# A change to a kernel

A Trainium2 kernel in raw Bass. Each change is traced through the code before it is run; then its result is given, and at the end why.

## The inputs

From the reference program:

~~~python
kernel_name = 'mk_perceiver_d4_seqx_r8_7ef273'
~~~

The reference program's inputs, by name, type and shape:

~~~text
x: float32 [64, 32, 128]
ctx_1024: float32 [64, 257, 128]
L0_xattn_W1: float32 [128, 128]
L0_xattn_b1: float32 [128]
L0_xattn_W2: float32 [128, 128]
L0_xattn_b2: float32 [128]
L0_xattn_gamma: float32 [128]
L0_xattn_beta: float32 [128]
L0_attn_A_log: float32 [128, 16]
L0_attn_D_param: float32 [128]
L0_attn_W_delta: float32 [128, 128]
L0_attn_b_delta: float32 [128]
L0_attn_W_B: float32 [128, 16]
L0_attn_W_C: float32 [128, 16]
L0_attn_W_router: float32 [128, 4]
L0_attn_Wg: float32 [4, 128, 256]
L0_attn_Wu: float32 [4, 128, 256]
L0_attn_Wd: float32 [4, 256, 128]
L0_attn_wn_exp: float32 [4, 256]
L0_attn_norm_w: float32 [128]
L0_ffn_router_w: float32 [128, 4]
L0_ffn_router_b: float32 [4]
L0_ffn_wq: float32 [4, 128, 128]
L0_ffn_bq: float32 [4, 128]
L0_ffn_wk: float32 [4, 128, 128]
L0_ffn_bk: float32 [4, 128]
L0_ffn_wv: float32 [4, 128, 128]
L0_ffn_bv: float32 [4, 128]
L0_ffn_wo: float32 [4, 128, 128]
L0_ffn_bo: float32 [4, 128]
L1_xattn_edge_index: int32 [2, 16]
L1_xattn_Wq: float32 [128, 128]
L1_xattn_bq: float32 [128]
L1_xattn_Wk: float32 [128, 128]
L1_xattn_bk: float32 [128]
L1_xattn_Wv: float32 [128, 128]
L1_xattn_bv: float32 [128]
L1_attn_w_q: float32 [128, 128]
L1_attn_w_k: float32 [128, 128]
L1_attn_w_v: float32 [128, 128]
L1_attn_w_o: float32 [128, 128]
L1_ffn_w12: float32 [8, 256, 128]
L1_ffn_w3: float32 [8, 128, 128]
L1_ffn_shared_w1: float32 [512, 128]
L1_ffn_shared_w2: float32 [512, 128]
L1_ffn_shared_w3: float32 [128, 512]
L1_ffn_router_w: float32 [8, 128]
L1_ffn_expert_bias: float32 [8]
L2_xattn_hW: float32 [128, 128]
L2_xattn_hb: float32 [128]
L2_xattn_cW: float32 [128, 128]
L2_xattn_cb: float32 [128]
L2_xattn_qW: float32 [128, 128]
L2_xattn_qb: float32 [128]
L2_xattn_kW: float32 [128, 128]
L2_xattn_kb: float32 [128]
L2_xattn_vW: float32 [128, 128]
L2_xattn_vb: float32 [128]
L2_xattn_oW: float32 [128, 128]
L2_xattn_ob: float32 [128]
L2_attn_wq: float32 [128, 128]
L2_attn_bq: float32 [128]
L2_attn_wk: float32 [128, 128]
L2_attn_bk: float32 [128]
L2_attn_wv: float32 [128, 128]
L2_attn_bv: float32 [128]
L2_attn_wo: float32 [128, 128]
L2_attn_bo: float32 [128]
L2_ffn_gate_w: float32 [16, 128]
L2_ffn_w1: float32 [16, 128, 512]
L2_ffn_w2: float32 [16, 512, 128]
L3_xattn_ln1_g: float32 [128]
L3_xattn_ln1_b: float32 [128]
L3_xattn_ln2_g: float32 [128]
L3_xattn_ln2_b: float32 [128]
L3_xattn_Wq: float32 [128, 1024]
L3_xattn_Wkv: float32 [128, 2048]
L3_xattn_Wo: float32 [1024, 128]
L3_attn_w_qkvw: float32 [128, 512]
L3_attn_w_out: float32 [128, 128]
L3_ffn_ln1_g: float32 [128]
L3_ffn_ln1_b: float32 [128]
L3_ffn_ln2_g: float32 [128]
L3_ffn_ln2_b: float32 [128]
L3_ffn_Wq: float32 [128, 128]
L3_ffn_Wk: float32 [128, 128]
L3_ffn_Wv: float32 [128, 128]
L3_ffn_Wo: float32 [128, 128]
L3_ffn_Wg: float32 [128, 8]
L3_ffn_W1: float32 [8, 128, 512]
L3_ffn_b1: float32 [8, 512]
L3_ffn_W2: float32 [8, 512, 128]
L3_ffn_b2: float32 [8, 128]
~~~

## The kernel

This version passes the check below. Parts that the changes do not touch are left out, as marked.

~~~python
from contextlib import ExitStack
import numpy as np
import concourse.bass as bass
from concourse import mybir
F32 = mybir.dt.float32
BF16 = mybir.dt.bfloat16
I32 = mybir.dt.int32
ALU = mybir.AluOpType
ACT = mybir.ActivationFunctionType
AXX = mybir.AxisListType.X
P = 128
NB, S, D = 64, 32, 128
# ... lines 13 to 17 left out
U = 257
# ... lines 19 to 21 left out
NG = H // HG
# ... lines 23 to 38 left out
KIND = {"outsq": "square", "ffn_relu": "relu", "gelu": "relu", "expA": "soft", "soft_exp": "exp", "high": "parts",
# ... lines 40 to 44 left out
        "mean": "ms", "totals": "ms", "zero": "cleared", "ones_row": "cleared", "second_dve": "second",
# ... lines 46 to 73 left out
    def due(self, *events):
        out = {}
        for event in events:
            if event is None:
                continue
            name, key = event
            if any(isinstance(k, int) and k < 0 for k in (key if isinstance(key, tuple) else (key,))):
                continue
            sem, value = ("any", 1) if self.tally.dry else self.tally.at[event]
            if value > max(self.seen.get(sem, 0), out.get(sem, 0)):
                out[sem] = value
        if self.tally.dry:
            return []
        self.seen.update(out)
        return [(self.tally.sem(sem), value) for sem, value in out.items()]
class Region:
    def __init__(self, arena, lo, hi):
        self.arena, self.lo, self.at, self.hi = arena, lo, lo, hi
# ... lines 92 to 148 left out
        self.arena = arena = stack.enter_context(nc.sbuf_tensor("arena", [P, ARENA], F32))
        self.PS = stack.enter_context(nc.psum_tensor("PS", [P, 8, 512], F32))
        keep = Region(arena, 0, 7200)
        self.X, self.XN = keep.take(NT, D), keep.take(NT, D)
# ... lines 153 to 175 left out
def norm_stats_dve(e, T, tag, q, src, eps, small, ready=None, twice=False, by_act=False, key=None):
# ... lines 177 to 204 left out
def norm_apply_dve(e, T, tag, q, dst, src, small, gamma=None, beta=None, twice=False, key=None):
# ... lines 206 to 228 left out
def norm_dve(e, T, tag, dst, src, eps, small, ready=None, gamma=None, beta=None, twice=False):
# ... lines 230 to 241 left out
def norm_pool(e, T, g, tag, small, twice=False, qs=range(NQ)):
# ... lines 243 to 246 left out
    norm_pool(e, T, g, tag, small, qs=(q,))
# ... lines 248 to 272 left out
def cols_pe(e, T, g, tag, src, free, banks, ready=None, warm=(0, 0, 0, 0), qs=range(NQ)):
# ... lines 274 to 291 left out
def cols_act(e, T, g, tag, dst, banks, by_position=False, qs=range(0, NQ, 2)):
# ... lines 293 to 297 left out
def cols_dve(e, T, g, tag, dst, banks, by_position=False, qs=range(1, NQ, 2)):
# ... lines 299 to 303 left out
def lin_pe(e, T, g, tag, w_, src, free, banks, ready, qs=range(NQ)):
# ... lines 305 to 311 left out
def lin_act(e, T, g, tag, dst, banks, bias=None, qs=range(0, NQ, 2)):
# ... lines 313 to 321 left out
def lin_dve(e, T, g, tag, dst, banks, bias=None, qs=range(1, NQ, 2)):
# ... lines 323 to 406 left out
def rows_to_x_dve(e, T, g, tag, b, q, bias=None, tmp=None):
# ... lines 408 to 428 left out
        norm_pool(e, T, self.g, self.n, self.g.small, qs=(q,))
    def start_dve(self, e, T, by_position=False):
# ... lines 431 to 437 left out
    def start_pe(self, e, T, free, fill=None):
# ... lines 439 to 443 left out
        cols_pe(e, T, g, self.n, g.XN, free, range(4), warm=warm, qs=range(NQ - 1))
        if fill is not None:
            fill()
        cols_pe(e, T, g, self.n, g.XN, free, range(4), warm=warm, qs=(NQ - 1,))
    def start_act(self, e, T, by_position=False):
# ... lines 449 to 458 left out
class CrossAttention:
# ... lines 460 to 500 left out
    def pe(self, e, T, free, ready, more, steps, idle, first=None):
# ... lines 502 to 566 left out
    def act(self, e, T, more, steps, first=None):
# ... lines 568 to 599 left out
    def dve(self, e, T, more, steps):
        tag, PS = self.tag, self.g.PS
        def maxima(i):
            st = self.st[i % 4]
            for w in T.due(("x_scores", (tag, i)), ("x_out", (tag, i - 4))):
                e.wait_ge(*w)
            e.tensor_reduce(st[:, 0:1], PS[:, i % 3, 0:U], AXX, ALU.max).then_inc(*T.step())
            for w in T.due(T.prev()):
                e.wait_ge(*w)
            if self.shift is None:
                e.tensor_scalar(st[:, 1:2], st[:, 0:1], -self.scale, None, ALU.mult).then_inc(*T.done("x_negmax", (tag, i)))
                return
            shift = self.shift[:, i:i + 1]
            e.scalar_tensor_tensor(out=st[:, 4:5], in0=st[:, 0:1], scalar=self.scale, in1=shift, op0=ALU.mult,
                                   op1=ALU.add).then_inc(*T.step())
            for w in T.due(T.prev()):
                e.wait_ge(*w)
            e.tensor_tensor(st[:, 1:2], shift, st[:, 4:5], ALU.subtract).then_inc(*T.done("x_negmax", (tag, i)))
# ... lines 618 to 630 left out
        maxima(0)
        for i in range(steps):
            if i + 1 < NT:
                maxima(i + 1)
# ... lines 635 to 690 left out
        cols_act(e, T, g, 0, g.XT, self.COLS, qs=(0,))
# ... lines 692 to 774 left out
class L0Attn(Layer):
# ... lines 776 to 778 left out
    def __init__(self, g):
# ... lines 780 to 785 left out
        self.rest = [room.take(QW) for _ in range(2)]
# ... lines 787 to 818 left out
    def pe(self, e, T):
# ... lines 820 to 841 left out
        def hidden(n, f):
# ... lines 843 to 845 left out
            for b, what, name, after in two[::-1] if f else two:
                for w in T.due(free[b], ("a0_y", q)):
                    e.wait_ge(*w)
                e.matmul(PS[:, b, :], W[what][:, at:at + P], self.yT[:, cut(q)], start=True, stop=True).then_inc(*T.done(name, (n, f)))
# ... lines 850 to 912 left out
    def act(self, e, T):
# ... lines 914 to 919 left out
        def prepare(q, k):
            c, r = cut(q), self.rest[q % 2]
# ... lines 922 to 1039 left out
    def dve(self, e, T):
# ... lines 1041 to 1045 left out
        def prepare(q, k):
            c, r = cut(q), self.rest[q % 2]
# ... lines 1048 to 1202 left out
class HeadStream:
    BANK, WIDE = 5, S + HG
    def __init__(self, g, tag, room, parts, xT, scale, OT, block=None, softcap=None):
# ... lines 1206 to 1213 left out
        self.rest = [room.take(H) for _ in range(2)]
# ... lines 1215 to 1286 left out
    def dve(self, e, T, more):
# ... lines 1288 to 1298 left out
        def divide(m):
            rest, both = self.rest[m % 2], PS[:, 7, 0:NG * self.WIDE].rearrange("p (n w) -> p n w", n=NG)
            for w in T.due(("h_average", (tag, m))):
                e.wait_ge(*w)
            e.reciprocal(rest.rearrange("p (n h) -> p n h", n=NG), both[:, :, S:]).then_inc(*T.step())
            for w in T.due(T.prev(), ("h_back", (tag, m - 2))):
                e.wait_ge(*w)
            e.tensor_tensor(self.mean[m % 2].rearrange("p (n h d) -> p n h d", n=NG, h=HG),
                            both[:, :, 0:S].rearrange("p n (h d) -> p n h d", h=HG),
                            spread(rest.rearrange("p (n h) -> p n h", n=NG), [P, NG, HG, HD], 3),
# ... lines 1309 to 1362 left out
    def pool(self, e, T, more, first=None, then=None):
# ... lines 1364 to 2072 left out
        before = None
# ... lines 2074 to 2138 left out
        before = None
# ... lines 2140 to 2274 left out
        self.before = [room.take(NT, E), room.take(NT, E)]
# ... lines 2276 to 2349 left out
        self.after.free = free
# ... lines 2351 to 2413 left out
        before, other = self.before
# ... lines 2415 to 2469 left out
class L3Cross(Layer):
# ... lines 2471 to 2514 left out
    def own(self, what, count=1):
        at = {"eps": 8, "minus": 9, "mixed": 16}[what]
# ... lines 2517 to 2968 left out
class L3Attn(Layer):
# ... lines 2970 to 2973 left out
    PASSES_AT = {0: (("first", 0), ("second", 0)), 1: (("sums", 0), ("first", 1)), 2: (("second", 1), ("sums", 1)),
# ... lines 2975 to 2979 left out
    MAXIMA_AT, TOTAL_AT, MIX_AT = {2: 0, 3: 1, 5: 2, 11: 3}, {5: 0, 7: 1, 10: 2, 14: 3}, {8: 0, 9: 1, 12: 2, 16: 3}
# ... lines 2981 to 3037 left out
    def passes_at(self, n):
        for q in range(self.LAST):
            for what, u in self.PASSES_AT.get(n - 16 * q - self.START, ()):
                yield what, self.NU * q + u
    def rest(self, table):
# ... lines 3043 to 3046 left out
    def store(self, e, T, q, half=None):
# ... lines 3048 to 3060 left out
    def fetch(self, e, T, q, half=None):
# ... lines 3062 to 3169 left out
        e.activation(self.a(U), self.a(U), ACT.Exp, scale=float(2 ** -0.5)).then_inc(*T.done("m3_exp", U))
    def step_act(self, e, T, n):
        for U in self.unit_at(n, self.EXP_AT):
# ... lines 3173 to 3178 left out
    def act(self, e, T):
# ... lines 3180 to 3182 left out
            for w in T.due(("m3_back_turned", q)):
                e.wait_ge(*w)
            e.copy(self.yT[q], PS[:, b, :]).then_inc(*T.done("m3_yT", q))
        for q in range(2):
            turned_back(q, q)
        self.apply_act(e, T, NT - 1)
        self.turned_act(e, T, NT - 1, 2)
        for k in (0, 2):
            self.features_act(e, T, self.LAST, k, 4 + k)
        for u in self.rest(self.EXP_AT):
            self.exp_act(e, T, self.unit(u))
        for u in range(self.NE):
            banks = PS[:, 4 * u:4 * u + 4, :]
            for w in T.due(("m3_less", u)):
                e.wait_ge(*w)
            e.activation(self.ex[u].rearrange("p j g -> p (j g)").rearrange("p (b n) -> p b n", b=4), banks, ACT.Exp,
                         scale=float(2 ** -0.5)).then_inc(*T.done("m3_exp", ("end", u)))
            if u == 0:
                e.activation(banks, banks, ACT.Exp, scale=float(2 ** -0.5)).then_inc(*T.done("m3_exp_again", u))
        for q in range(2, NQ):
            turned_back(q, q - 2)
    def pass_pool(self, e, T, what, U):
        NU = self.NU
        q = U // NU
        features = [("m3_z_act", (q, k)) for k in range(4)]
        a, b = self.a(U), self.b(U)
        a4, b4 = self.by_four(a), self.by_four(b)
        if what == "first":
            for w in T.due(*features, ("m3_mixed", U - 3)):
                e.wait_ge(*w)
            e.tensor_tensor(a4, spread(self.of(U, 0, 0), self.wide, 3), spread(self.of(U, 1, 0), self.wide, 2),
                            ALU.mult).then_inc(*T.done("m3_first", U))
        if what == "second":
            for w in T.due(*features, ("m3_mixed", U - 3)):
                e.wait_ge(*w)
            e.tensor_tensor(b4, spread(self.of(U, 0, 1), self.wide, 3), spread(self.of(U, 1, 1), self.wide, 2),
                            ALU.mult).then_inc(*T.done("m3_second_pool", U))
        if what == "sums":
            for w in T.due(("m3_first", U), ("m3_second_pool", U)):
                e.wait_ge(*w)
            e.tensor_tensor(a, a, b, ALU.add).then_inc(*T.done("m3_sums", U))
        if what == "less":
            x = self.least[:, U % NU, :].rearrange("p (j h) -> p j h", h=self.NP)
            for w in T.due(("m3_least", U), ("m3_sums", U)):
                e.wait_ge(*w)
            e.tensor_tensor(a4, a4, spread(x, self.wide, 3), ALU.subtract).then_inc(*T.done("m3_less_pool", U))
        if what == "weigh":
            for w in T.due(("m3_exp", U), ("m3_sums", U)):
                e.wait_ge(*w)
            e.tensor_tensor(b4, a4, spread(self.of(U, 2, 1), self.wide, 2), ALU.mult).then_inc(*T.done("m3_weighed", (U, 0)))
        if what == "weigh_more":
            for w in T.due(("m3_total", U), ("m3_weighed", (U, 0))):
                e.wait_ge(*w)
            e.tensor_tensor(a4, a4, spread(self.of(U, 2, 0), self.wide, 2), ALU.mult).then_inc(*T.done("m3_weighed", (U, 1)))
    def root_pool(self, e, T, t):
        g = self.g
        root_pool(e, T, g, g.small[:, t, 7:8], ("m3", t), ("norm_var", ("m3", t)))
        for w in T.due(("norm_root", ("m3", t))):
            e.wait_ge(*w)
        e.tensor_tensor(g.small[:, t, 1:2], g.small[:, t, 0:1], g.small[:, t, 7:8], ALU.mult).then_inc(*T.done("norm_shift", ("m3", t)))
    def step_pool(self, e, T, n):
        for what, U in self.passes_at(n):
            self.pass_pool(e, T, what, U)
        t = self.stats_at(n)
        if t is not None:
            self.root_pool(e, T, t)
    def pool(self, e, T):
        fence_before(e, T, self.n)
        features = [("m3_z_act", (self.LAST, 2)), ("m3_z_dve", (self.LAST, 3))]
        rest = [(what, self.unit(u)) for several in self.rest(self.PASSES_AT) for what, u in several]
        def products(u):
            for w in T.due(*features):
                e.wait_ge(*w)
            e.tensor_tensor(self.pa[u].rearrange("p j (h g) -> p j h g", g=self.NP), spread(self.at_end(u, 0, 0), self.wide_end, 3),
                            spread(self.at_end(u, 1, 0), self.wide_end, 2), ALU.mult).then_inc(*T.done("m3_first", ("end", u)))
        def weighed(u):
            for w in T.due(("m3_exp", ("end", u))):
                e.wait_ge(*w)
            for f in range(1 + u):
                m = e.tensor_tensor(self.by_four(self.vp[u][:, f, :]), self.ex[u].rearrange("p j (h g) -> p j h g", g=self.NP),
# ... lines 3263 to 3273 stand in the diff
        for q in range(self.LAST):
            self.after.begin_pool(e, T, q)
    def stats_dve(self, e, T, t):
        s, own = self.g.small[:, t, :], self.around.own
        for w in T.due(("k3_added", t)):
            e.wait_ge(*w)
        e.bn_stats(s[:, 0:6], self.g.X[:, t, :]).then_inc(*T.step())
        for w in T.due(T.prev()):
            e.wait_ge(*w)
        e.bn_aggr(s[:, 6:8], s[:, 0:6]).then_inc(*T.step())
        for w in T.due(T.prev()):
            e.wait_ge(*w)
        e.tensor_tensor(s[:, 0:1], own("minus"), s[:, 6:7], ALU.mult).then_inc(*T.step())
        e.tensor_tensor(s[:, 7:8], own("eps"), s[:, 7:8], ALU.add).then_inc(*T.done("norm_var", ("m3", t)))
    def maxima_dve(self, e, T, U):
        for w in T.due(("m3_sums", U), ("m3_less_pool", U - self.NU)):
            e.wait_ge(*w)
        e.tensor_reduce(self.least[:, U % self.NU, :], self.a(U).rearrange("p (r g) -> p r g", g=self.NP), AXX,
                        ALU.max).then_inc(*T.done("m3_least", U))
    def total_dve(self, e, T, U):
        total = self.total[:, U % self.NU, :]
        for w in T.due(("m3_exp", U)):
            e.wait_ge(*w)
        e.tensor_reduce(total, self.a(U).rearrange("p (r g) -> p r g", g=self.NP), AXX, ALU.add).then_inc(*T.done("m3_total", U))
    def mix_dve(self, e, T, U, sums):
        q, u = divmod(U, self.NU)
        n = self.JU * self.NP
        total, mixed = self.total[:, u, :], sums.rearrange("p (e r) -> p e r", e=2)
        e.reciprocal(total, total).then_inc(*T.step())
        for w in T.due(("m3_weighed", (U, 1)), ("m3_mixed", U - 1)):
            e.wait_ge(*w)
        e.tensor_reduce(sums, self.ab[U % 3].rearrange("p e (r g) -> p (e r) g", g=self.NP), AXX, ALU.add).then_inc(*T.step())
        for w in T.due(T.prev()):
            e.wait_ge(*w)
        e.tensor_tensor(mixed, mixed, spread(total, [P, 2, n], 1), ALU.mult).then_inc(*T.step())
        for w in T.due(T.prev(), (f"m3_back{q - 1}", (None, "out", 3, 1)) if q else None):
            e.wait_ge(*w)
        dst = self.o.rearrange("p h (j e) -> p e j h", e=2)[:, :, self.JU * u:self.JU * u + self.JU, :]
        for f in range(2):
            m = e.tensor_tensor(dst[:, f], mixed[:, f].rearrange("p (j h) -> p j h", h=self.NP), self.of(U, 3, f), ALU.mult)
        m.then_inc(*T.done("m3_mixed", U))
    def step_dve(self, e, T, n):
        for U in self.unit_at(n, self.MIX_AT):
            self.mix_dve(e, T, U, self.around.own("mixed", P))
        for U in self.unit_at(n, self.TOTAL_AT):
            self.total_dve(e, T, U)
        for U in self.unit_at(n, self.MAXIMA_AT):
            self.maxima_dve(e, T, U)
        t = self.stats_at(n)
        if t is not None:
            self.stats_dve(e, T, t)
    def dve(self, e, T):
        g, PS, NP, JE = self.g, self.g.PS, self.NP, self.JE
        fence_before(e, T, self.n)
        features = [("m3_z_act", (self.LAST, 2)), ("m3_z_dve", (self.LAST, 3))]
        def features_out(k):
            for w in T.due(("m3_z_out", (self.LAST, k)), ("m3_mixed", self.NU * (self.LAST - 2) + self.NU - 1)):
                e.wait_ge(*w)
            e.tensor_copy(self.z[self.LAST % 2][:, 4 * k:4 * k + 4, :], four(PS[:, 4 + k, :])).then_inc(*T.done("m3_z_dve", (self.LAST, k)))
        def products(u):
            for w in T.due(*features):
                e.wait_ge(*w)
            e.tensor_tensor(self.pb[u].rearrange("p j (h g) -> p j h g", g=NP), spread(self.at_end(u, 0, 1), self.wide_end, 3),
                            spread(self.at_end(u, 1, 1), self.wide_end, 2), ALU.mult).then_inc(*T.done("m3_second_dve", ("end", u)))
        def maxima(u):
            rows = PS[:, 4 * u:4 * u + 4, :].rearrange("p b (r g) -> p (b r) g", g=NP)
            for w in T.due(("m3_scores", u)):
                e.wait_ge(*w)
            e.tensor_reduce(self.least_end[:, u], rows, AXX, ALU.max, negate=True).then_inc(*T.done("m3_least", ("end", u)))
        def weigh(u):
            total = self.total_end[:, u]
            for w in T.due(("m3_exp", ("end", u))):
                e.wait_ge(*w)
            e.tensor_reduce(total, self.ex[u].rearrange("p j (h g) -> p (j h) g", h=NP), AXX, ALU.add).then_inc(*T.step())
            for w in T.due(T.prev()):
                e.wait_ge(*w)
            e.reciprocal(total, total).then_inc(*T.step())
            if u:
                return
            for w in T.due(("m3_exp_again", u)):
                e.wait_ge(*w)
            scores = PS[:, 4 * u:4 * u + 4, :].rearrange("p b (j h g) -> p (b j) h g", h=NP, g=NP)
            e.tensor_tensor(self.by_four(self.vp[u][:, 1, :]), scores, spread(self.at_end(u, 2, 1), self.wide_end, 2),
                            ALU.mult).then_inc(*T.step())
        def mix(u):
            total, mixed = self.total_end[:, u], PS[:, 4 * u, 0:2 * JE * NP]
            for w in T.due(("m3_weighed", ("end", u)), T.prev()):
                e.wait_ge(*w)
            e.tensor_reduce(mixed, self.vp[u].rearrange("p e (r g) -> p (e r) g", g=NP), AXX, ALU.add).then_inc(*T.step())
            mixed = mixed.rearrange("p (e r) -> p e r", e=2)
            for w in T.due(T.prev()):
                e.wait_ge(*w)
            e.tensor_tensor(mixed, mixed, spread(total, [P, 2, JE * NP], 1), ALU.mult).then_inc(*T.step())
            for w in T.due(T.prev(), (f"m3_back{self.LAST - 1}", (None, "out", 3, 1))):
                e.wait_ge(*w)
            dst = self.o.rearrange("p h (j e) -> p e j h", e=2)[:, :, JE * u:JE * u + JE, :]
            for f in range(2):
                m = e.tensor_tensor(dst[:, f], mixed[:, f].rearrange("p (j h) -> p j h", h=NP), self.at_end(u, 3, f), ALU.mult)
            m.then_inc(*T.done("m3_mixed", ("end", u)))
        def residual(q, b):
            x = self.rows_of(q)
            for w in T.due(("m3_rows", q)):
                e.wait_ge(*w)
            e.tensor_tensor(x, four(PS[:, b, :]), x, ALU.add).then_inc(*T.done("m3_added", q))
            for w in T.due(("m3_added", q)):
                e.wait_ge(*w)
            self.after.begin_dve(e, T, q)
        self.stats_dve(e, T, NT - 1)
        mixes, totals, maximas = ([self.unit(u) for u in self.rest(x)] for x in (self.MIX_AT, self.TOTAL_AT, self.MAXIMA_AT))
        self.total_dve(e, T, totals[0])
        self.maxima_dve(e, T, maximas[0])
        features_out(1)
# ... lines 3386 to 3398 stand in the diff
        mix(1)
        residual(2, 0)
        for q in range(NQ - 1):
            self.after.begin_rows_dve(e, T, q)
        residual(3, 1)
class L3Ffn(Layer):
    n, ends, E, F, K = 11, 12, 8, 512, 2
    ROW = D + 2
    TILES = (2 * NTOK - E) // P + E
    WIDTH = F + 4 * D + 4
    RING, SLOTS, LEAD = 8, 12, 5
    EARLY = NT * (D + 8)
    BANKS = (5, 5, 5), (5, 5, 5), (5, 5, 2), (3, 7, 3)
    def __init__(self, g):
        self.g = g
        E, W = self.E, g.W
        early = Region(g.arena, ARENA - self.EARLY, ARENA)
        self.small, self.hr = early.take(NT, 8), early.take(NT, D)
        room = Region(g.arena, g.MID_LO, ARENA - self.EARLY)
        self.qT, self.kT, self.OT = room.take(NTOK), room.take(NTOK), room.take(NTOK)
        self.heads = HeadStream(g, 11, room, [(self.qT, self.kT, lambda q: [lin("f3_q", q)], lambda q: [lin("f3_k", q)], W["f3_Wv"], None)],
                                g.XT, float(1.0 / np.sqrt(np.float32(HD))), self.OT)
        self.fill = room.take(NT, self.ROW)
        self.rows = [room.take(NT, self.ROW) for _ in range(2)]
        self.logits, self.probs = room.take(NT, E), room.take(NT, E)
        self.sel, self.key = [room.take(NT, E) for _ in range(2)], room.take(4, E)
        self.both = room.take(NT * E // 2).bitcast(BF16).rearrange("p (t e) -> p t e", e=E)
        self.run, self.runh = room.take(NT + 1, E), room.take(NT * E // 2).bitcast(BF16).rearrange("p (t e) -> p t e", e=E)
        self.upto, self.ones = room.take(P // 2).bitcast(BF16), room.take(P // 2).bitcast(BF16)
        self.top, self.first, self.place = [room.take(4) for _ in range(2)], room.take(4), room.take(4, E)
        self.ex, self.den, self.slotf = room.take(NT), room.take(4), room.take(4)
        self.slot = [room.take(NT).bitcast(I32) for _ in range(2)]
        self.count, self.tiles, self.end, self.skip = (room.take(1, parts=E) for _ in range(4))
        self.full, self.past = room.take(NT, parts=E), room.take(self.TILES, parts=E)
        self.listf, self.list = room.take(self.TILES, parts=1), room.take(self.TILES, parts=1).bitcast(I32)
        self.w = [room.take(self.WIDTH) for _ in range(self.RING)]
        self.x = [room.take(self.ROW) for _ in range(self.SLOTS)]
        self.xT, self.hT, self.y = [room.take(P) for _ in range(2)], [room.take(4, P) for _ in range(3)], [room.take(D) for _ in range(4)]
        self.wT = room.take(NTOK, parts=E)
        self.back = [ap.rearrange("p (t d) -> p t d", d=D) for ap in (self.qT, self.kT)]
    def begin_dve(self, e, T, q):
        norm_stats_dve(e, T, "f3_h", 0, self.g.X[:, q::NQ, :], 1e-5, self.small[:, q::NQ, :], twice=True, key=q)
    def begin_pool(self, e, T, q):
        root_pool(e, T, self.g, self.small[:, q::NQ, 0:2], ("f3_h", q), ("norm_var", ("f3_h", q)))
    def begin_rows_dve(self, e, T, q):
        W = self.g.W
        norm_apply_dve(e, T, "f3_h", 0, self.hr[:, q::NQ, :], self.g.X[:, q::NQ, :], self.small[:, q::NQ, :], W["f3_g1"], W["f3_b1"],
                       twice=True, key=q)
    def once(self, e, T, quarters):
        for q in quarters:
            for t in range(4 * q, 4 * q + 4):
                i = e.tensor_scalar(self.g.XN[:, t, :], self.g.X[:, t, :], self.small[:, t, 6:7], self.small[:, t, 0:1],
                                    ALU.subtract, ALU.mult)
            i.then_inc(*T.done("normed", (11, q)))
    def half(self, e, T):
        fence_before(e, T, self.n + 1)
    def since(self, m, n):
        x = self.heads.done(m - n)
        return x[1] if x is not None and x[1] < NQ - 1 else None
    def normed(self, q):
        return "normed", ("f3_m", q)
    def loaded(self, k):
        return f"f3_tile{k % self.SLOTS}", k
    def weighed(self, k):
        return f"f3_weights{k % self.RING}", k
    def sp(self, e, T):
        g, t, E = self.g, self.g.t, self.E
        lists = t["lists"].rearrange("(a p) w -> a p w", p=P)
        fence_before(e, T, self.n)
        for w in T.due(("f3_zero", 0)):
            e.wait_ge(*w)
        for x in range(E):
            e.dma_start(t["lists"][NTOK * x:NTOK * x + NTOK, :].rearrange("(p a) w -> p a w", p=P),
                        self.fill).then_inc(*T.done("f3_slots_in", x, 16))
        e.dma_start(lists[NT * E], self.fill[:, 0, :]).then_inc(*T.done("f3_slots_in", E, 16))
        def weights(k):
            for w in T.due(("f3_down", k - self.RING)):
                e.wait_ge(*w)
            at = e.value_load(self.list[0:1, k:k + 1], min_val=0, max_val=NT * E)
            x = g.nc.s_assert_within(at >> 4, 0, E)
# ... lines 3479 to 3544 left out
        for name, out, left, right, before in (("count", g.PS[0:E, 4, 0:1], self.run[:, NT, :], C["ones"][:, 0:1], ("f3_counts", NQ - 1)),
                                               ("end", g.PS[0:E, 4, 0:1], C["upto"][0:E, 0:E], self.tiles, ("f3_tiles", 0)),
                                               ("list", g.PS[0:1, 4, 0:self.TILES], self.skip, self.past, ("f3_past", 0))):
# ... lines 3548 to 4019 left out
~~~

## The check

Each version is built for the chip and then run in the instruction-level simulator with its race detector on. The run must end, and the outputs must be finite and agree with the reference within bounds. A version can fail by a data race, a semaphore race, a deadlock, NaN or inf, wrong values, a read of memory that it has not written, or a refusal by the build. The simulator fills memory that was never written with NaN and refuses most reads of bytes that still belong to an earlier tile.

## Change 1, to the kernel above

~~~diff
--- before.py
+++ after.py
@@ -3263,11 +3263,11 @@
                                     spread(self.at_end(u, 2, f), self.wide_end, 2), ALU.mult)
             m.then_inc(*T.done("m3_weighed", ("end", u)))
         self.root_pool(e, T, NT - 1)
-        for what, U in rest[:-2]:
+        for what, U in rest[:2]:
             self.pass_pool(e, T, what, U)
         products(0)
         products(1)
-        for what, U in rest[-2:]:
+        for what, U in rest[2:]:
             self.pass_pool(e, T, what, U)
         weighed(0)
         weighed(1)
@@ -3386,13 +3386,13 @@
         features_out(3)
         products(0)
         products(1)
-        self.total_dve(e, T, totals[1])
         for q in range(2):
             residual(q, q)
         self.mix_dve(e, T, mixes[0], self.mixed)
         maxima(0)
+        self.total_dve(e, T, totals[1])
+        maxima(1)
         self.mix_dve(e, T, mixes[1], self.mixed)
-        maxima(1)
         weigh(0)
         weigh(1)
         mix(0)
~~~

### Trace

1. Hunk by hunk.
- Pool, `rest[:-2]` → `rest[:2]`: only two leftover passes now run before `products(0)`, `products(1)`, which write `pa`.
- Pool, `rest[-2:]` → `rest[2:]`: the other leftover passes run after both products, before `weighed`.
- DVE: `self.total_dve(e, T, totals[1])` leaves its place before the residuals. It writes `total[:, U % NU, :]` and increments `m3_total`.
- DVE: it lands after `maxima(0)`, followed by `maxima(1)` (banks 4 to 7, `least_end[:, 1]`), then `mix_dve(mixes[1])`.

2. Which units remain? The three tables hold four units each, so NU = 4. The tail uses two mixes, two totals and one maximum, which fits leftovers from step 10 on: totals at 10 and 14 (units 2, 3), maximum at 11 (unit 3), mixes at 12 and 16 (units 2, 3). With LAST = 3 these are U = 10 and U = 11. `a`/`b` rotate over three slots: `ab[1]` for 10, `ab[2]` for 11.

3. Can the Pool split deadlock? Pool `products` waits on `("m3_z_dve", (self.LAST, 3))`, which DVE produces after `total_dve(10)` and `maxima_dve(11)`. Those need `m3_exp` 10 and `m3_sums` 11. If `sums` 11 stood in `rest[2:]`, there would be a cycle. The middle of `PASSES_AT` is left out. `first` for U = 11 needs `m3_mixed` 8 (step 8), and its maximum is at step 11, so `sums` near the start of the leftovers is natural, but this is not proved. No cycle follows from printed lines.

4. The later DVE waits: `mix_dve(10)` needs `m3_weighed` (10, 1). Pool reaches that after the products, and DVE has already issued its own features and products. `total_dve(11)` needs exp 11, hence Pool's `less` 11, hence `maxima_dve(11)`, issued early. Pool's `weigh_more` 11 needs `m3_total` 11, now issued after `maxima(0)` and before `mix_dve(11)`. No printed wait turns back on itself.

5. Does `maxima(1)` moved ahead of `mix_dve(11)` block? It waits `m3_scores` 1. The PE stream is left out. The scores take products from Pool and DVE, both issued earlier; `mix_dve(11)` writes `o` and `mixed`, not banks 4 to 7. No bank clash is introduced between these two DVE instructions.

6. Neighbours of the moved total. `total_dve(11)` ends with `e.tensor_reduce(total, ...).then_inc(*T.done("m3_total", U))`, writing `total[:, 3, :]`. `mix_dve(11)` opens with `e.reciprocal(total, total).then_inc(*T.step())`, and no wait stands before it. What orders that read after the write?

7. Before the change: total 11, then `residual(0, 0)`, whose add is followed by `for w in T.due(("m3_added", q))` on DVE itself, a later DVE completion. Both residuals do this, and `mix_dve(10)` adds waits on `T.prev()`. Total 11 was therefore settled long before its reciprocal.

8. After the change the sequence is `tensor_reduce` into `total[:, 3, :]`; the wait for `m3_scores` 1; `tensor_reduce` into `least_end[:, 1]`; `reciprocal(total, total)`. Could the scores wait carry the order? Its inputs are `products(1)` on Pool, issued before `rest[2:]`, and DVE's early products. The consumer of `m3_total` 11 is Pool's `weigh_more` 11, near the end of the leftovers, feeding `m3_weighed` (11, 1). DVE waits for that event only after the reciprocal. `maxima(1)` has an increment, but DVE does not wait on it before the reciprocal.

9. Does DVE queue order suffice? The Trainium skill's VectorE page says the drain does not make a same-engine read-after-write safe and that the compiler treats one as needing a semaphore. It also reports that one intervening DVE op removed the stale read on silicon, and `maxima(1)` is one. That is a measurement, not a semaphore edge. This kernel waits on `T.prev()` between its dependent DVE steps: `weigh` waits between the same reduce and reciprocal. A second clash on the same bytes: Pool's `weigh_more` does not read `total`, so only the DVE pair matters.

10. Unit 10 is unaffected: total 10 is followed by both residuals' waits before `mix_dve(10)`.

11. Weighing. A cycle through `rest[2:]` would need unseen table entries; it stays possible. The unguarded pair on `total[:, 3, :]` stands in printed lines on every schedule: the removed cover was the residuals' waits. The race detector should report the reciprocal against the total's write, so a data race is forecast.

Verdict before the run: it fails with a data race (chance of passing: 19 in 100).

### Result

The version failed with a data race.

~~~text
RaceCondition: Single-core race (core 0)
READ(arena) without proper synchronization with prior op WRITE(arena) which is DVE instruction #3106, but this READ is only synchronized with DVE instructions through #3105.
Prior Instruction I-20263 : DVE TensorReduce wait:S[s_act_exp]>=419 out=[dt.float32@arena_set+20968:[[53200, 128], [1, 64]]] in=[dt.float32@arena_set+44305:[[53200, 128], [16, 64], [1, 16]]] op=AluOpType.add axis=AxisListType.X  update:S[s_dve_least]++1
Current Instruction I-20266 : DVE Reciprocal out=[dt.float32@arena_set+20968:[[53200, 128], [1, 64]]] in=[dt.float32@arena_set+20968:[[53200, 128], [1, 64]]]  update:S[s_dve_dve_step]++1
~~~

## Trying a fix

Steps 6 to 9 found this fault. I-20263, DVE #3106, is `total_dve(11)`, and I-20266 is the opening reciprocal of `mix_dve(11)`, on the same 64 floats at `arena_set+20968`. Synchronization stops at #3105. The reciprocal must wait for `("m3_total", U)`.

~~~diff
--- before.py
+++ after.py
@@ -3300,4 +3300,6 @@
         n = self.JU * self.NP
         total, mixed = self.total[:, u, :], sums.rearrange("p (e r) -> p e r", e=2)
+        for w in T.due(("m3_total", U)):
+            e.wait_ge(*w)
         e.reciprocal(total, total).then_inc(*T.step())
         for w in T.due(("m3_weighed", (U, 1)), ("m3_mixed", U - 1)):
~~~

The wait names the completion that publishes the total, and that reduce is already issued on DVE, so the wait cannot close a cycle. `T.due` emits nothing where the count is already seen. The remaining risk is a hidden second race: `maxima(1)` now precedes `mix_dve(11)`, so the exponent and `weighed(1)` no longer imply that mix. If `ex` or `vp` shares bytes with `ab` or `mixed`, that shows next. A pass is somewhat more likely than not. Chance of passing: 66 in 100.

The patched version passed the check.

The pass confirms that a wait on the total's own event closes the reported race, and that the feared second race was not reported; it was not run on a chip. The patch cures the fault and keeps every moved line. It serves each call of `mix_dve`, so no other place needs mending. "`total_dve(11)`" and "`mix_dve(11)`" are likely: the number rests on the left-out `unit` and `LAST`.

## Why change 1 failed

The deciding rule comes from the message and from the Trainium skill's VectorE page: queue order on one engine does not make a read after a write safe. In the passing kernel the reciprocal was covered by the residuals' `m3_added` waits, on later DVE completions, and by the `T.prev()` waits of `mix_dve(mixes[0], ...)`. That page also measured that one intervening DVE op removes the stale read, and `maxima(1)` stands between, so harm on a chip is unclear.

The trace in hindsight. The forecast was right. Steps 6 to 8 decided it.

Step 5 is incomplete where it says "`mix_dve(11)` writes `o` and `mixed`": the reciprocal also writes `total`, the very bytes of the race.

Steps 3, 4, 5 and 8 rested in part on left-out lines: the middle of `PASSES_AT`, and the streams behind `m3_scores` and `m3_exp`. That DVE does not wait on `maxima(1)` before the reciprocal is in printed lines. The numbers 10 and 11 in step 2 assume LAST = 3 and the unprinted `unit`.

The possible Pool cycle is settled: the patched version keeps the same `rest[:2]` and `rest[2:]` split and ends.

To carry over. When a DVE write is moved closer to its DVE reader, list the waits that used to lie between them and that implied the write's completion: on the write itself, on a later DVE completion, or on another engine's event that follows one of these. If none remains, queue order alone does not cover the read after the write, and the reader needs such a wait or an explicit drain; the write's own event is the most direct one to wait for.
